# A change to a kernel

A Trainium2 kernel in raw Bass. Each change is traced through the code before it is run; then its result is given, and at the end why.

## The inputs

From the reference program:

~~~python
kernel_name = 'mk_sandwich_d1_jaxref_r8_7fdab2'
_drawn_inputs = setup_inputs
def setup_inputs(seed: int=0):
    np.random.seed(seed)
    _w = jnp.asarray
    def _L0_attn_setup():
        import jax, jax.numpy as jnp
        import numpy as np
        B, T, C, R = (8, 128, 128, 64)
        EPS = 1e-05
        key = jax.random.key(seed)
        ks = jax.random.split(key, 8)
        x = jax.random.normal(ks[0], (B, T, C), dtype=jnp.float32)
        W_attn = jax.random.normal(ks[1], (3 * C, C), dtype=jnp.float32) * 0.02
        W_proj = jax.random.normal(ks[2], (C, C), dtype=jnp.float32) * 0.02
        lora_attn_A = jax.random.normal(ks[3], (C, R), dtype=jnp.float32) * 0.02
        lora_attn_B = jax.random.normal(ks[4], (R, 3 * C), dtype=jnp.float32) * 0.02
        lora_proj_A = jax.random.normal(ks[5], (C, R), dtype=jnp.float32) * 0.02
        lora_proj_B = jax.random.normal(ks[6], (R, C), dtype=jnp.float32) * 0.02
        bn_gamma = jnp.ones((3 * C,), dtype=jnp.float32)
        bn_beta = jnp.zeros((3 * C,), dtype=jnp.float32)
        return {'x': x, 'W_attn': W_attn, 'W_proj': W_proj, 'lora_attn_A': lora_attn_A, 'lora_attn_B': lora_attn_B, 'lora_proj_A': lora_proj_A, 'lora_proj_B': lora_proj_B, 'bn_gamma': bn_gamma, 'bn_beta': bn_beta}
    _L0_attn_in = _L0_attn_setup()
    def _L0_ffn_setup():
        import jax, jax.numpy as jnp
        import numpy as np
        E = 16
        F_C = 2.0
        D = 128
        I = 4 * D
        IS = 2 * D
        B, S = (4, 128)
        key = jax.random.key(seed)
        ks = jax.random.split(key, 8)
        w = 0.02
        return {'hidden_states': jax.random.normal(ks[0], (B, S, D), dtype=jnp.float32), 'gate_w': jax.random.normal(ks[1], (E, D), dtype=jnp.float32) * w, 'Wg': jax.random.normal(ks[2], (E, I, D), dtype=jnp.float32) * w, 'Wu': jax.random.normal(ks[3], (E, I, D), dtype=jnp.float32) * w, 'Wd': jax.random.normal(ks[4], (E, D, I), dtype=jnp.float32) * w, 'Sg': jax.random.normal(ks[5], (IS, D), dtype=jnp.float32) * w, 'Su': jax.random.normal(ks[6], (IS, D), dtype=jnp.float32) * w, 'Sd': jax.random.normal(ks[7], (D, IS), dtype=jnp.float32) * w}
    _L0_ffn_in = _L0_ffn_setup()
    _d = {'L0_attn_x': _L0_attn_in['x'], 'L0_attn_W_attn': _L0_attn_in['W_attn'], 'L0_attn_W_proj': _L0_attn_in['W_proj'], 'L0_attn_lora_attn_A': _L0_attn_in['lora_attn_A'], 'L0_attn_lora_attn_B': _L0_attn_in['lora_attn_B'], 'L0_attn_lora_proj_A': _L0_attn_in['lora_proj_A'], 'L0_attn_lora_proj_B': _L0_attn_in['lora_proj_B'], 'L0_attn_bn_gamma': _L0_attn_in['bn_gamma'], 'L0_attn_bn_beta': _L0_attn_in['bn_beta'], 'L0_ffn_gate_w': _L0_ffn_in['gate_w'], 'L0_ffn_Wg': _L0_ffn_in['Wg'], 'L0_ffn_Wu': _L0_ffn_in['Wu'], 'L0_ffn_Wd': _L0_ffn_in['Wd'], 'L0_ffn_Sg': _L0_ffn_in['Sg'], 'L0_ffn_Su': _L0_ffn_in['Su'], 'L0_ffn_Sd': _L0_ffn_in['Sd']}
    _x0 = _d['L0_attn_x']
    _d['L0_attn_x'] = jax.random.normal(jax.random.fold_in(jax.random.key(seed), 1), (16, 256, 128), dtype=_x0.dtype)
    del _x0
    return _d
def setup_inputs(seed=0):
    import zlib
    import numpy as np
    out = dict(_drawn_inputs(seed))
    spreads = {'L0_attn_bn_gamma': (1.0, 0.2), 'L0_attn_bn_beta': (0.0, 0.1)}
    factors = {}
    for name, (base, spread) in spreads.items():
        noise = np.random.default_rng([zlib.crc32(name.encode()), seed]).standard_normal(out[name].shape)
        drawn = base * np.exp(spread * noise) if base else spread * noise
        out[name] = jnp.asarray(drawn.astype(out[name].dtype))
    for name, factor in factors.items():
        out[name] = (out[name] * factor).astype(out[name].dtype)
    return out
~~~

## The kernel

This version passes the check below. Parts that the changes do not touch are left out, as marked.

~~~python
from contextlib import ExitStack
import concourse.bass as bass
from concourse import mybir
F32 = mybir.dt.float32
BF16 = mybir.dt.bfloat16
F16 = mybir.dt.float16
I32 = mybir.dt.int32
ALU = mybir.AluOpType
ACT = mybir.ActivationFunctionType
AX = mybir.AxisListType.X
P = 128
EPS = 1e-5
MASKED = -1.0e30
ds = bass.ds
def pipeline(eng, body, steps, lo, hi, turn=2):
    for n in range(lo):
        body(n // turn, n % turn)
    with eng.Fori(lo // turn, hi // turn) as h:
        for k in range(turn):
            body(h, k)
    for n in range(hi, steps):
        body(n // turn, n % turn)
def stage(h, k, behind, count, turn=2):
    n = turn * h + k - behind
    if isinstance(n, int) and not 0 <= n < count:
        return None
    return n, h + (k - behind) // turn, (k - behind) % turn
def need(eng, semaphore, value):
    if not isinstance(value, int) or value > 0:
        eng.wait_ge(semaphore, value)
def build(nc, x, low_rank_in, attn_w_in, ffn_w_in, w_experts, out):
    TOK = x.shape[0]
    D = x.shape[1]
    NT = TOK // P
    B = TOK // 256
    R = low_rank_in.shape[0]
    E = w_experts.shape[0]
    CAP = TOK * 2 // E
    NS = CAP // P
    IC = w_experts.shape[2] // (3 * P)
    GU = 2 * IC * P
    SC = (ffn_w_in.shape[1] - E) // (3 * P)
    NG = TOK // 512
# ... lines 44 to 53 left out
    with ExitStack() as ctx:
        def sb(name, shape, dt=F32):
            return ctx.enter_context(nc.sbuf_tensor(name, shape, dt))
        def sem(name):
            return ctx.enter_context(nc.semaphore(name))
        bank = [ctx.enter_context(nc.psum_tensor(f"bank{i}", [P, 512], F32)) for i in range(8)]
        x_sb = sb("x_sb", [P, NT, D])
        xT = sb("xT", [P, TOK])
        ident = sb("ident", [P, P])
        ident16 = sb("ident16", [P, P], BF16)
        causal = sb("causal", [P, 384], BF16)
        ones16 = sb("ones16", [P, P], F16)
        before = sb("before", [P, P], F16)
        differ = sb("differ", [P, P], F16)
        shift = sb("shift", [P, P], F16)
# ... lines 69 to 102 left out
        outw = sb("outw", [P, 2, D])
# ... lines 104 to 115 left out
        probs = sb("probs", [P, 2, 384])
        psums = sb("psums", [P, 2, 2])
        rsums = sb("rsums", [P, 2, 2])
        probsT = sb("probsT", [P, 2, 384])
        f = sb("f", [P, 2, 2, D])
        stat2 = sb("stat2", [P, 2, 4, 6])
# ... lines 122 to 125 left out
        xr = sb("xr", [P, 2, 2, D])
# ... lines 127 to 148 left out
        above_sum = sb("above_sum", [P, E, 32], F16)
        equal_sum = sb("equal_sum", [P, E, 32], F16)
        equal_taken = sb("equal_taken", [P, E, 32], F16)
        wanted = sb("wanted", [P, E])
        equal_before = sb("equal_before", [P, E])
        wanted_here = sb("wanted_here", [P, E])
        chunk_base = sb("chunk_base", [P, E], F16)
        rank_steps = sb("rank_steps", [P, E, 33], F16)
        first_rank = sb("first_rank", [P, E])
# ... lines 158 to 161 left out
        idx_in = sb("idx_in", [P, 4, NS], I32)
        idx_out = sb("idx_out", [P, 4, NS], I32)
# ... lines 164 to 172 left out
        weight = sb("weight", [P, 4, NS])
# ... lines 174 to 176 left out
        hid = sb("hid", [P, 2, IC, CAP])
        eo = sb("eo", [P, 2, NS, D])
# ... lines 179 to 204 left out
        exp_done = sem("exp_done")
        rsums_done = sem("rsums_done")
        probs_turned = sem("probs_turned")
        probsT_ready = sem("probsT_ready")
# ... lines 209 to 211 left out
        f_done = sem("f_done")
        f_ready = sem("f_ready")
        f_stats = sem("f_stats")
# ... lines 215 to 220 left out
        xr_ready = sem("xr_ready")
        xr_stored = [sem(f"xr_stored{i}") for i in range(2)]
        xr_turned = sem("xr_turned")
        xrT_ready = sem("xrT_ready")
# ... lines 225 to 236 left out
        sh_up_done = sem("sh_up_done")
        sh_gelu = sem("sh_gelu")
        sh_up = sem("sh_up")
# ... lines 240 to 243 left out
        rank_dve = sem("rank_dve")
# ... lines 245 to 257 left out
        kept = sem("kept")
        gate_done = sem("gate_done")
        up_done = sem("up_done")
# ... lines 261 to 266 stand in the diff
        fin_step = sem("fin_step")
        fin_var = sem("fin_var")
        fin_pow = sem("fin_pow")
# ... lines 270 to 275 left out
        A_STEPS, A_LO, A_HI = B + 6, 8, B - 2
# ... lines 277 to 284 left out
        def _(sp):
            for g in range(NG):
# ... lines 287 to 296 left out
            def body(h, k):
                if s := stage(h, k, -1, B):
                    load_now(s[0], s[2])
                if s := stage(h, k, 4, B):
                    n, _, kk = s
                    sp.wait_ge(xr_ready, n + 1)
                    sp.dma_start(table_v[:, ds(2 * n, 2), 0:D], xr[:, kk, :, :]).then_inc(xr_stored[kk], 16)
                if s := stage(h, k, 5, B):
                    n, _, kk = s
                    sp.wait_ge(xrT_ready, n + 1)
                    sp.dma_start(xT[:, ds(256 * n, 256)], xrT[:, kk, :]).then_inc(xrT_kept[kk], 16)
            sp.wait_ge(xT_ready, NG)
# ... lines 309 to 349 left out
        def _(pool):
# ... lines 351 to 398 left out
            step(nc.gpsimd.iota(slot_col[:], pattern=[[P, NS], [0, 32]], base=0, channel_multiplier=1,
# ... lines 400 to 402 left out
            nc.gpsimd.memset(rank_steps[:, :, 32:33], 1.0).then_inc(consts_ready, 1)
            def body(h, k):
                if s := stage(h, k, 2, B + 2):
                    n, _, kk = s
                    pool.wait_ge(norm_var, n + 1)
                    need(pool, xr_ready, n - 2)
                    nc.gpsimd.tensor_tensor(rstd2[:, kk, :], veps2[:, kk, :], neg_half[:, :],
                                            ALU.pow).then_inc(norm_pow, 1)
            pipeline(pool, body, A_STEPS, A_LO, A_HI)
            with pool.Fori(0, NG // 2) as h:
                for k in range(2):
                    g = 2 * h + k
                    for c in range(SC):
                        pool.wait_ge(sh_gelu, SC * g + c + 1)
                        pool.wait_ge(sh_up, SC * g + c + 1)
                        nc.gpsimd.tensor_tensor(shid[:, k, c, :], sgelu[:, c, :], sup[:, c, :],
                                                ALU.mult).then_inc(sh_hid, 1)
            def gather(s):
                n, _, k4 = s
                k = k4 % 2
# ... lines 423 to 425 left out
                need(pool, kept, n - 1)
                pool.sem_inc(pool_waited, 1)
                for t in range(NS):
                    nc.gpsimd.indirect_dma_start(
                        out=xg[:, k, t, :], out_offset=None, in_=table[:, :],
                        in_offset=bass.IndirectOffsetOnAxis(ap=idx_in[:, k4, t:t + 1], axis=0)).then_inc(gathered[k], 16)
            def scatter(s):
                n, h, k4 = s
# ... lines 434 to 446 stand in the diff
            def experts(h, k):
                if s := stage(h, k, -2, E, E_TURN):
                    gather(s)
                if s := stage(h, k, 1, E, E_TURN):
                    scatter(s)
            for b in range(2):
                pool.wait_ge(xr_stored[b], 16 * (B // 2))
            gather((0, 0, 0))
            gather((1, 0, 1))
            pipeline(pool, experts, E + 1, E_LO, E_HI, E_TURN)
            def last(h, k):
                if s := stage(h, k, 0, NG):
                    g, _, kk = s
# ... lines 460 to 463 left out
                if s := stage(h, k, 1, NG):
# ... lines 465 to 467 left out
                    nc.gpsimd.tensor_tensor(x_sb[:, t, :], x_sb[:, t, :], acc_sb[:, t, :],
                                            ALU.add).then_inc(fin_ready_pool, 1)
            pipeline(pool, last, NG + 1, 2, NG)
        @block.tensor
        def _(pe):
            pe.wait_ge(consts_ready, 1)
            def prepare():
                pe.wait_ge(attn_loaded, 16 * 2)
                nc.tensor.matmul(bank[3][:, 0:384], ident[:, :], wa[:, :], start=True, stop=False)
                nc.tensor.matmul(bank[3][:, 0:384], aat[:, :], ab[:, :], start=False, stop=True).then_inc(prep_pe, 1)
                nc.tensor.matmul(bank[4][:, 0:D], ident[:, :], wp[:, :], start=True, stop=False)
                nc.tensor.matmul(bank[4][:, 0:D], pat[:, :], pb[:, :], start=False, stop=True).then_inc(prep_pe, 1)
                pe.wait_ge(prep_act, 2)
                for j in range(3):
                    last = nc.tensor.transpose(bank[5][:, j * P:(j + 1) * P], wm_raw[:, j * D:(j + 1) * D], ident[:, :])
                last.then_inc(prep_pe, 1)
                nc.tensor.transpose(bank[6][:, 0:P], wmp[:, :], ident[:, :]).then_inc(prep_pe, 1)
                pe.wait_ge(prep_act, 4)
                for j in range(3):
                    last = nc.tensor.transpose(bank[3][:, j * P:(j + 1) * P], wmT[:, j * D:(j + 1) * D], ident[:, :])
                last.then_inc(prep_pe, 1)
                nc.tensor.matmul(bank[4][:, 0:D], wp[:, :], wmpT[:, :], start=True, stop=True).then_inc(prep_pe, 1)
            def turn(h, k):
                if s := stage(h, k, 0, NG):
# ... lines 492 to 495 left out
                    for j in range(4):
                        last = nc.tensor.transpose(bank[k][:, j * P:(j + 1) * P], xn[:, k, j, 0:D], ident[:, :])
                    last.then_inc(ln1_turned, 1)
                    first = isinstance(g, int) and g == 0
                    final = isinstance(g, int) and g == NG - 1
                    for j in range(4):
                        last = nc.tensor.matmul(bank[2][:, 0:D + 1], xn[:, k, j, 0:D], xn[:, k, j, :],
                                                start=first and j == 0, stop=final and j == 3)
                    last.then_inc(ln1_used, 1)
                    if isinstance(g, int) and g == 1:
                        prepare()
            pipeline(pe, turn, NG, 2, NG - 2)
            pe.wait_ge(fold_dve, 1)
            nc.tensor.matmul(bank[3][:, 0:384], gram[:, 0:D], wmT[:, :], start=True, stop=True).then_inc(fold_pe, 1)
            for j in range(3):
                last = nc.tensor.matmul(bank[4][:, j:j + 1], wmT[:, j * D:(j + 1) * D], gram[:, D:D + 1],
                                        start=True, stop=True)
            last.then_inc(fold_pe, 1)
            pe.wait_ge(fold_dve, 2)
            for j in range(3):
                last = nc.tensor.matmul(bank[5][:, j:j + 1], wgram[:, j * D:(j + 1) * D], ones[:, 0:1],
                                        start=True, stop=True)
            last.then_inc(fold_pe, 1)
# ... lines 519 to 525 left out
            pe.wait_ge(xT_ready, NG)
            pe.wait_ge(ffn_loaded, 16)
            def body(h, k):
                s0, s1, s2 = stage(h, k, 0, B), stage(h, k, 1, B), stage(h, k, 2, B)
                if s0:
                    n, _, kk = s0
                    sp_bank = bank[1 + kk]
                    need(pe, exp_done, 2 * (n - 1))
                    nc.tensor.matmul(sp_bank[:, 0:384], ident16[:, :], causal[:, :], start=True, stop=False)
                    pe.wait_ge(z_copied, n + 1)
# ... lines 536 to 556 stand in the diff
                    pe.wait_ge(vals_copied, n + 1)
                    need(pe, f_ready, 2 * n)
                    nc.tensor.matmul(bank[5][:, 0:P], probsT[:, kk, 0:P], vals[:, kk, 0:P], start=True, stop=True)
                    nc.tensor.matmul(bank[5][:, P:256], probsT[:, kk, P:256], vals[:, kk, 0:P],
# ... lines 561 to 566 stand in the diff
                    need(pe, vals_copied, n)
                    for j in range(2):
# ... lines 569 to 576 stand in the diff
                    for j in range(2):
                        last = nc.tensor.matmul(bank[7][:, ds(2 * E * n + E * j, E)], xrT[:, kk, j * P:(j + 1) * P],
                                                gate[:, :], start=True, stop=True)
                    last.then_inc(logits_done, 1)
            def turn_queries(n):
                need(pe, z_copied, n)
                nc.tensor.matmul(bank[0][:, 0:256], mix[:, :], xT[:, ds(256 * n, 256)],
                                 start=True, stop=True).then_inc(z_done, 1)
            turn_queries(0)
            pipeline(pe, body, A_STEPS, A_LO, A_HI)
            pe.wait_ge(soft_dve, 5)
            for a in range(4):
                last = nc.tensor.transpose(bank[0][:, a * P:(a + 1) * P],
                                           score[:, 8 * a:8 * a + 8, :].rearrange("p t e -> p (t e)"), ident[:, :])
            last.then_inc(score_turned, 1)
            for b in range(2):
                pe.wait_ge(xrT_kept[b], 16 * (B // 2))
            pe.wait_ge(consts_ready, 2)
            def shared(h, k):
                s0, s1 = stage(h, k, 0, NG), stage(h, k, 1, NG)
                def out_half(a):
                    if s1:
                        g, _, kk = s1
                        if a == 0:
                            pe.wait_ge(sh_hid, SC * (g + 1))
                            need(pe, sh_out_copied, g)
                        for j in range(2 * a, 2 * a + 2):
                            for c in range(SC):
                                last = nc.tensor.matmul(bank[5][:, j * D:(j + 1) * D],
                                                        shid[:, kk, c, j * P:(j + 1) * P], sd[:, c, :],
                                                        start=c == 0, stop=c == SC - 1)
                        if a == 1:
                            last.then_inc(sh_out_done, 1)
                def sum_counts(c):
                    if s0 and not (isinstance(s0[0], int) and SC * s0[0] + c >= DIGITS):
                        pe.wait_ge(counted, SC * s0[0] + c + 1)
                        nc.tensor.matmul(bank[6][:, 0:7], same_expert[:, :], count[:, :],
                                         start=True, stop=True).then_inc(counts_summed, 1)
                for c in range(SC):
                    if s0 and isinstance(s0[0], int) and SC * s0[0] + c == DIGITS:
                        pe.wait_ge(rank_dve, 1)
                        nc.tensor.transpose(bank[0][:, 0:E], least_wide[0:E, :], ident[0:E, 0:E]).then_inc(rank_pe, 1)
                    if s0:
                        g = s0[0]
                        cols = ds(512 * g, 512)
                        need(pe, sh_gelu, SC * (g - 1) + c + 1)
                        nc.tensor.matmul(bank[1 + c][:, :], sg[:, c * P:(c + 1) * P], xT[:, cols],
                                         start=True, stop=True).then_inc(sh_gate_done, 1)
                        need(pe, sh_up, SC * (g - 1) + c + 1)
                        nc.tensor.matmul(bank[3 + c][:, :], su[:, c * P:(c + 1) * P], xT[:, cols],
# ... lines 627 to 647 stand in the diff
                n, _, k = s
                pe.wait_ge(started_ready, n + 1)
                need(pe, idx_step, PER_IDX * n)
                for t in range(NS):
                    last = nc.tensor.matmul(bank[0][:, t * 33:t * 33 + 33], started[:, k % 2, t * P:(t + 1) * P],
                                            rank_steps[:, ds(n, 1), :].rearrange("p a j -> p (a j)"),
                                            start=True, stop=True)
                last.then_inc(looked_up, 1)
            def turn_tokens(s):
                n, h, k = s
                pe.wait_ge(gathered[k % 2], 16 * NS * (2 * h + k // 2 + 1))
                need(pe, xgT_lo_ready, n)
                for t in range(NS):
                    last = nc.tensor.transpose(bank[1][:, t * P:(t + 1) * P], xg[:, k % 2, t, 0:D], ident[:, :])
                last.then_inc(xg_turned, 1)
# ... lines 663 to 667 left out
            def gate_up(s, c):
                n, _, k = s
# ... lines 670 to 678 left out
            def down(s):
                n, h, k4 = s
                k = k4 % 2
                pe.wait_ge(down_loaded[k], 16 * (2 * h + k4 // 2 + 1))
# ... lines 683 to 692 stand in the diff
                    gate_up(this, 0)
                if s := stage(h, k, 1, E, E_TURN):
                    down(s)
                if this:
                    gate_up(this, 1)
                if s := stage(h, k, -1, E, E_TURN):
# ... lines 699 to 701 left out
                if s := stage(h, k, -3, E, E_TURN):
# ... lines 703 to 708 left out
            pipeline(pe, experts, E + 1, E_LO, E_HI, E_TURN)
        @block.scalar
        def _(act):
# ... lines 712 to 726 left out
            def first_norm(h, k):
                if s := stage(h, k, 0, NG):
                    g, _, kk = s
# ... lines 730 to 735 left out
                if s := stage(h, k, 1, NG):
                    g, _, kk = s
                    act.wait_ge(ln1_turned, g + 1)
                    nc.scalar.activation(xT[:, ds(512 * g, 512)], bank[kk][:, :], ACT.Copy).then_inc(xT_ready, 1)
                    if isinstance(g, int) and g == 1:
                        prepare()
            pipeline(act, first_norm, NG + 1, 4, NG)
            def body(h, k):
                s0 = stage(h, k, 0, B)
                if s := stage(h, k, 1, B):
                    n, _, kk = s
# ... lines 747 to 752 stand in the diff
                    need(act, logits_done, n - 1)
                    need(act, xrT_kept[kk], 16 * hh)
                    nc.scalar.activation(xrT[:, kk, :], bank[6][:, 0:256], ACT.Copy).then_inc(xrT_ready, 1)
                if s0:
                    n, _, kk = s0
                    act.wait_ge(max_step, PER_MAX * (n + 1))
                    need(act, probs_turned, n - 1)
                    need(act, rsums_done, n - 1)
                    for j, (lo, hi) in enumerate(((0, P), (P, 384))):
                        nc.scalar.activation(probs[:, kk, lo:hi], bank[1 + kk][:, lo:hi], ACT.Exp,
                                             bias=nbias[:, kk, j:j + 1], scale=SCALE,
                                             accum_out=psums[:, kk, j:j + 1]).then_inc(exp_done, 1)
# ... lines 765 to 772 stand in the diff
                    need(act, xr_turned, n - 1)
                    need(act, xr_stored[kk], 16 * hh)
                    for j in range(2):
                        last = nc.scalar.activation(
                            xr[:, kk, j, :], x_sb[:, ds(2 * n + j, 1), :].rearrange("p a d -> p (a d)"),
                            ACT.Identity, bias=shift2[:, kk, j:j + 1], scale=rstd2[:, 1 - kk, 2 + j:3 + j])
                    last.then_inc(xr_ready, 1)
            def copy_queries(n, k):
                act.wait_ge(z_done, n + 1)
                need(act, scores_done, n - 1)
                nc.scalar.activation(zT[:, k, :], bank[0][:, 0:256], ACT.Identity,
                                     bias=mix_bias[:, 0:1]).then_inc(z_copied, 1)
            copy_queries(0, 0)
            pipeline(act, body, A_STEPS, A_LO, A_HI)
# ... lines 787 to 790 left out
            def shared(h, k):
                if s := stage(h, k, 0, NG):
                    g = s[0]
                    for c in range(SC):
                        act.wait_ge(sh_gate_done, SC * g + c + 1)
                        need(act, sh_hid, SC * (g - 1) + c + 1)
                        nc.scalar.activation(sgelu[:, c, :], bank[1 + c][:, :], ACT.Gelu).then_inc(sh_gelu, 1)
                        act.wait_ge(sh_up_done, SC * g + c + 1)
                        nc.scalar.activation(sup[:, c, :], bank[3 + c][:, :], ACT.Copy).then_inc(sh_up, 1)
                if s := stage(h, k, 1, NG):
                    g, hh, kk = s
                    act.wait_ge(sh_out_done, g + 1)
# ... lines 803 to 809 stand in the diff
                act.wait_ge(gu_loaded[k], 16 * (2 * h + k4 // 2 + 1))
                need(act, up_done, IC * (n - 1))
                nc.scalar.activation(w_gu_hi[:, k, :], w_gu[:, k, :], ACT.Copy, scale=W_UP).then_inc(gu_hi_ready, 1)
            def tokens_hi(s):
                n, _, k = s
# ... lines 815 to 817 left out
            def experts(h, k):
                this, following = stage(h, k, 0, E, E_TURN), stage(h, k, -1, E, E_TURN)
# ... lines 820 to 829 left out
                if following:
                    tokens_hi(following)
                gelus(2)
# ... lines 833 to 840 stand in the diff
                g, _, kk = stage(h, k, 0, NG)
                act.wait_ge(fin_shift, g + 1)
                for i in range(4):
# ... lines 844 to 846 left out
            pipeline(act, last_norm, NG, 2, NG)
        @block.vector
        def _(dve):
            nc.vector.memset(xn[:, :, :, D:D + 1], 1.0).then_inc(ln1_step, 1)
            nc.vector.memset(stat2[:, :, :, :], 1.0).then_inc(ln1_step, 1)
            LN1 = 8
            def stats(h, j, k):
                g = 4 * h + j
                dve.wait_ge(x_loaded[j], 16 * (h + 1))
                for i in range(4):
                    nc.vector.bn_stats(stat[:, k, i, :],
# ... lines 858 to 863 left out
                nc.vector.tensor_scalar(veps[:, k, :], mv[:, k, :, 1], EPS, None, ALU.add).then_inc(ln1_var, 1)
            def norm(g, k):
                dve.wait_ge(ln1_rstd, g + 1)
                need(dve, ln1_done_act, 2 * (g - 1))
                nc.vector.scalar_tensor_tensor(out=shiftm[:, k, :], in0=mv[:, k, :, 0], scalar=-1.0, in1=rstd[:, k, :],
                                               op0=ALU.mult, op1=ALU.mult).then_inc(ln1_shift, 1)
                need(dve, ln1_used, g - 1)
                for i in range(2):
                    nc.vector.tensor_scalar(xn[:, k, i, 0:D],
                                            x_sb[:, ds(4 * g + i, 1), :].rearrange("p a d -> p (a d)"),
                                            mv[:, k, i, 0:1], rstd[:, k, i:i + 1], ALU.subtract,
                                            ALU.mult).then_inc(ln1_done, 1)
# ... lines 876 to 884 left out
            dve.wait_ge(ln1_used, NG)
            nc.vector.tensor_scalar(gram[:, :], bank[2][:, 0:D + 1], 1.0 / TOK, None, ALU.mult).then_inc(fold_dve, 1)
            dve.wait_ge(fold_pe, 2)
            dve.wait_ge(prep_act, 6)
            nc.vector.tensor_tensor(wgram[:, :], bank[3][:, 0:384], wmT[:, :], ALU.mult).then_inc(fold_dve, 1)
            nc.vector.tensor_copy(bn[:, 0, :], bank[4][:, 0:3]).then_inc(fold_dve, 1)
            dve.wait_ge(fold_dve, 3)
            nc.vector.tensor_tensor(bn[:, 1, :], bn[:, 0, :], bn[:, 0, :], ALU.mult).then_inc(fold_dve, 1)
# ... lines 893 to 898 left out
            nc.vector.tensor_scalar(bn[:, 4, :], bn[:, 2, :], EPS, None, ALU.add).then_inc(fold_dve, 1)
            dve.wait_ge(fold_pow, 1)
            nc.vector.tensor_tensor(bn[:, 6, :], bn[:, 5, :], gamma[:, :], ALU.mult).then_inc(fold_dve, 1)
            dve.wait_ge(fold_dve, 8)
            nc.vector.tensor_tensor(bn[:, 1, :], bn[:, 0, :], bn[:, 6, :], ALU.mult).then_inc(fold_dve, 1)
            dve.wait_ge(fold_dve, 9)
            nc.vector.tensor_tensor(bn[:, 7, :], beta[:, :], bn[:, 1, :], ALU.subtract).then_inc(fold_dve, 1)
            for j in range(3):
                nc.vector.tensor_scalar(wns[:, j, :], wn[:, j, :], bn[:, 6, j:j + 1], None, ALU.mult).then_inc(fold_dve, 1)
# ... lines 908 to 915 left out
            nc.vector.tensor_reduce(outw_mean[:, :], outw_raw[:, :, :], AX, ALU.add).then_inc(fold_mean, 1)
            dve.wait_ge(fold_mean, 1)
            nc.vector.scalar_tensor_tensor(out=outw[:, :, :], in0=outw_mean[:, :].unsqueeze(2).to_broadcast([P, 2, D]),
                                           scalar=-1.0 / D, in1=outw_raw[:, :, :],
                                           op0=ALU.mult, op1=ALU.add).then_inc(fold_dve, 1)
            dve.wait_ge(fold_dve, 19)
            def body(h, k):
                if s := stage(h, k, 1, B):
                    n, _, kk = s
                    dve.wait_ge(exp_done, 2 * n + 2)
                    need(dve, f_ready, 2 * (n - 1))
                    nc.vector.reciprocal(rsums[:, kk, :], psums[:, kk, :]).then_inc(rsums_done, 1)
                if s := stage(h, k, 0, B):
                    n, _, kk = s
                    dve.wait_ge(scores_done, n + 1)
                    for j, (lo, hi) in enumerate(((0, P), (P, 384))):
                        nc.vector.tensor_reduce(top[:, kk, j:j + 1], bank[1 + kk][:, lo:hi], AX,
# ... lines 933 to 938 stand in the diff
                    need(dve, xr_ready, n - 1)
                    nc.vector.scalar_tensor_tensor(out=shift2[:, kk, :], in0=mv2[:, 1 - kk, 2:4, 0], scalar=-1.0,
                                                   in1=rstd2[:, 1 - kk, 2:4], op0=ALU.mult,
                                                   op1=ALU.mult).then_inc(shift_ready, 1)
                if s := stage(h, k, 3, B):
                    n, _, kk = s
                    dve.wait_ge(norm_pow, n + 1)
                    for j in range(2):
                        xt = x_sb[:, ds(2 * n + j, 1), :].rearrange("p a d -> p (a d)")
                        nc.vector.scalar_tensor_tensor(out=xt, in0=f[:, kk, j, :], scalar=rstd2[:, kk, j:j + 1],
                                                       in1=xt, op0=ALU.mult, op1=ALU.add).then_inc(x2_ready, 1)
                    for j in range(2):
                        dve.wait_ge(x2_ready, 2 * n + 1 + j)
# ... lines 952 to 968 stand in the diff
                        dve.wait_ge(f_stats, 2 * n + 2)
                    if not isinstance(n, int) or 0 < n <= B:
                        dve.wait_ge(x2_stats, 2 * n)
                    dve.sem_inc(dve_waited, 1)
                    for j in range(4):
                        nc.vector.bn_aggr(mv2[:, kk, j, :], stat2[:, kk, j, :]).then_inc(norm_aggr, 1)
                    dve.wait_ge(norm_aggr, 4 * n + 4)
                    nc.vector.tensor_scalar(veps2[:, kk, :], mv2[:, kk, :, 1], EPS, None, ALU.add).then_inc(norm_var, 1)
            pipeline(dve, body, A_STEPS, A_LO, A_HI)
            dve.wait_ge(logits_done, B)
# ... lines 979 to 984 left out
            nc.vector.tensor_reduce(rsum[:, :], logit[:, :, :], AX, ALU.add).then_inc(soft_dve, 1)
# ... lines 986 to 988 left out
            nc.vector.tensor_tensor(score[:, :, :], logit[:, :, :], rinv[:, :].unsqueeze(2).to_broadcast([P, NT, E]),
                                    ALU.mult).then_inc(soft_dve, 1)
# ... lines 991 to 998 left out
            nc.vector.memset(count[:, 3:7], float(CAP)).then_inc(search_step, 1)
# ... lines 1000 to 1011 left out
            def search(i, k, side):
                dve.wait_ge(search_step, FIRST + PER * i)
                for j in range(3):
                    last = nc.vector.tensor_scalar(hits[:, j, :], by_expert[:, :], cand[:, k, j:j + 1].bitcast(F32), None,
                                                   ALU.is_ge, ALU.add, accum_out=count[:, j:j + 1])
                last.then_inc(counted, 1)
# ... lines 1018 to 1021 left out
                nc.vector.tensor_scalar(enough[:, :], bank[6][:, 0:7], float(CAP), None,
                                        ALU.is_ge, ALU.add, accum_out=four_plus_digit[:, :]).then_inc(search_step, 1)
# ... lines 1024 to 1035 left out
            def ranks():
                nc.vector.tensor_copy(least_wide[0:E, :],
                                      cand[0:E, 1, 0:1].bitcast(F32).to_broadcast([E, P])).then_inc(rank_dve, 1)
                dve.wait_ge(rank_pe, 1)
                nc.vector.tensor_copy(least[:, :], bank[0][:, 0:E]).then_inc(rank_dve, 1)
                dve.wait_ge(rank_dve, 2)
# ... lines 1042 to 1044 left out
                nc.vector.tensor_tensor(above[:, :, :], ch, lw, ALU.is_gt).then_inc(rank_dve, 1)
                nc.vector.tensor_tensor(equal[:, :, :], ch, lw, ALU.is_equal).then_inc(rank_dve, 1)
                def flat(a):
                    return a[:, :, :].rearrange("p e j -> p (e j)")
                for i, (src, dst) in enumerate(((above, above_sum), (equal, equal_sum))):
                    dve.wait_ge(rank_dve, 3 + i)
# ... lines 1051 to 1070 stand in the diff
                n, _, k = s
                need(dve, looked_up, n - 1)
                nc.vector.tensor_scalar(started[:, k % 2, :], slot_row[:, :], first_rank[:, ds(n, 1)], None,
                                        ALU.is_ge).then_inc(started_ready, 1)
            def index(s):
                n, h, k4 = s
                dve.wait_ge(looked_up, n + 1)
                lk = bank[0][:, 0:NS * 33].rearrange("p (t j) -> p t j", j=33)
                nc.vector.tensor_tensor(passed[:, :, :], lk[:, :, 0:32], slot_col[:, :, :], ALU.is_le).then_inc(idx_step, 1)
                dve.wait_ge(idx_step, PER_IDX * n + 1)
                nc.vector.tensor_reduce(passed_sum[:, :], passed[:, :, :], AX, ALU.add).then_inc(idx_step, 1)
                dve.wait_ge(idx_step, PER_IDX * n + 2)
                nc.vector.scalar_tensor_tensor(out=idx_f[:, :], in0=lk[:, :, 32], scalar=32.0, in1=passed_sum[:, :],
                                               op0=ALU.mult, op1=ALU.add).then_inc(idx_step, 1)
                dve.wait_ge(idx_step, PER_IDX * n + 3)
                nc.vector.tensor_scalar(idx_in[:, k4, :], idx_f[:, :], -32.0, None, ALU.add).then_inc(idx_step, 1)
            def keep_scores(s):
                n, h, k4 = s
                dve.wait_ge(gathered[k4 % 2], 16 * NS * (2 * h + k4 // 2 + 1))
                need(dve, eo_scaled, 2 * (n - 3))
                nc.vector.tensor_scalar(weight[:, k4, :].unsqueeze(2), xg[:, k4 % 2, :, ds(D + n, 1)], 1.0 / W_UP, None,
                                        ALU.mult).then_inc(kept, 1)
            def weights_lo(s):
                n, _, k4 = s
                k = k4 % 2
                dve.wait_ge(gu_hi_ready, n + 1)
                need(dve, up_done, IC * (n - 1))
                nc.vector.scalar_tensor_tensor(out=w_gu_lo[:, k, :], in0=w_gu[:, k, :], scalar=W_UP,
                                               in1=w_gu_hi[:, k, :], op0=ALU.mult,
                                               op1=ALU.subtract).then_inc(gu_lo_ready, 1)
            def tokens_lo(s):
                n, _, k4 = s
                k = k4 % 2
                dve.wait_ge(xgT_hi_ready, n + 1)
                need(dve, up_done, IC * (n - 1))
                nc.vector.tensor_tensor(xgT_lo[:, k, :], bank[1][:, :], xgT_hi[:, k, :],
                                        ALU.subtract).then_inc(xgT_lo_ready, 1)
# ... lines 1108 to 1113 stand in the diff
                nc.vector.tensor_copy(idx_out[:, k4, :], idx_in[:, k4, :]).then_inc(eo_scaled, 1)
                nc.vector.tensor_tensor(eo[:, k, :, :], bank[6 + k][:, :].rearrange("p (t d) -> p t d", d=D),
                                        weight[:, k4, :].unsqueeze(2).to_broadcast([P, NS, D]),
                                        ALU.mult).then_inc(eo_scaled, 1)
            def experts(h, k):
                this, following = stage(h, k, 0, E, E_TURN), stage(h, k, -1, E, E_TURN)
                later = stage(h, k, -3, E, E_TURN)
                def hidden(c):
                    if this:
                        n, _, kk = this
                        if c == 0:
                            need(dve, eo_done, n - 1)
                        dve.wait_ge(gelu_done, IC * n + c + 1)
                        dve.wait_ge(up_done, IC * n + c + 1)
                        nc.vector.tensor_tensor(hid[:, kk % 2, c, :], gelu[:, c % 2, :], bank[4 + c % 2][:, :],
                                                ALU.mult).then_inc(hid_done, 1)
# ... lines 1130 to 1134 left out
                if s := stage(h, k, 1, E, E_TURN):
# ... lines 1136 to 1217 left out
~~~

## The check

Each version is built for the chip and then run in the instruction-level simulator with its race detector on. The run must end, and the outputs must be finite and agree with the reference within bounds. A version can fail by a data race, a semaphore race, a deadlock, NaN or inf, wrong values, a read of memory that it has not written, or a refusal by the build. The simulator fills memory that was never written with NaN and refuses most reads of bytes that still belong to an earlier tile. The race detector takes semaphore waits and drains, with what follows from them, as order. Queue order serves between TensorE's matmuls and transposes, except in the row-tile case below; on another engine it does not order a compute instruction's write after an earlier compute instruction's read, whatever the distance. It also counts as data races, when nothing orders them, two engines on one PSUM bank and 32-partition quadrant, reads included; two matmuls from different row tiles of one tiling mode into one bank and quadrant; and two Pool instructions in which different Q7 cores both read or both write the same 16 partitions, the cores being counted from each operand's start partition. A wait on an engine's compute instruction covers its earlier compute instructions. Most reads of SBUF or PSUM bytes last written under another tensor's name are refused, padding included.

## Change 1, to the kernel above

~~~diff
--- before.py
+++ after.py
@@ -261,6 +261,8 @@
         gelu_done = sem("gelu_done")
         hid_done = sem("hid_done")
         eo_done = sem("eo_done")
+        tail_done = sem("tail_done")
+        tail_scaled = sem("tail_scaled")
         eo_scaled = sem("eo_scaled")
         scattered = [sem(f"scattered{i}") for i in range(2)]
         sum_loaded = [sem(f"sum_loaded{i}") for i in range(4)]
@@ -434,13 +436,17 @@
                 k, pair = k4 % 2, 2 * h + k4 // 2
                 for g in range(2):
                     pool.wait_ge(sh_stored[g], 16 * (NG // 2))
-                pool.wait_ge(eo_scaled, 2 * (n + 1))
+                tail = isinstance(n, int) and n == E - 1
+                if not tail:
+                    pool.wait_ge(eo_scaled, 2 * (n + 1))
                 if k == 0:
                     need(pool, scattered[1], 16 * NS * pair)
                 else:
                     pool.wait_ge(scattered[0], 16 * NS * (pair + 1))
                 pool.sem_inc(pool_waited, 1)
                 for t in range(NS):
+                    if tail:
+                        pool.wait_ge(tail_scaled, t + 2)
                     nc.gpsimd.indirect_dma_start(
                         out=acc[:, :], out_offset=bass.IndirectOffsetOnAxis(ap=idx_out[:, k4, t:t + 1], axis=0),
                         in_=eo[:, k, t, :], in_offset=None, compute_op=ALU.add).then_inc(scattered[k], 16)
@@ -536,21 +542,6 @@
                     nc.tensor.matmul(sp_bank[:, 0:P], zT[:, kk, 0:P], xT[:, ds(256 * n, P)], start=False, stop=False)
                     nc.tensor.matmul(sp_bank[:, P:384], zT[:, kk, P:256], xT[:, ds(256 * n, 256)],
                                      start=False, stop=True).then_inc(scores_done, 1)
-                if s1:
-                    n, _, kk = s1
-                    pe.wait_ge(exp_done, 2 * n + 2)
-                    need(pe, probsT_ready, n)
-                    for j in range(3):
-                        last = nc.tensor.transpose(bank[3][:, j * P:(j + 1) * P], probs[:, kk, j * P:(j + 1) * P],
-                                                   ident[:, :])
-                    last.then_inc(probs_turned, 1)
-                if s := stage(h, k, 5, B):
-                    n, _, kk = s
-                    pe.wait_ge(xr_ready, n + 1)
-                    need(pe, xrT_ready, n)
-                    for j in range(2):
-                        last = nc.tensor.transpose(bank[6][:, j * P:(j + 1) * P], xr[:, kk, j, :], ident[:, :])
-                    last.then_inc(xr_turned, 1)
                 if s2:
                     n, _, kk = s2
                     pe.wait_ge(probsT_ready, n + 1)
@@ -561,6 +552,23 @@
                                      start=True, stop=False)
                     nc.tensor.matmul(bank[5][:, P:256], probsT[:, kk, 256:384], vals[:, kk, P:256],
                                      start=False, stop=True).then_inc(f_done, 1)
+                if s1:
+                    n, _, kk = s1
+                    pe.wait_ge(exp_done, 2 * n + 2)
+                    need(pe, probsT_ready, n)
+                    for j in range(3):
+                        last = nc.tensor.transpose(bank[3][:, j * P:(j + 1) * P], probs[:, kk, j * P:(j + 1) * P],
+                                                   ident[:, :])
+                    last.then_inc(probs_turned, 1)
+                if s := stage(h, k, -1, B):
+                    turn_queries(s[0])
+                if s := stage(h, k, 5, B):
+                    n, _, kk = s
+                    pe.wait_ge(xr_ready, n + 1)
+                    need(pe, xrT_ready, n)
+                    for j in range(2):
+                        last = nc.tensor.transpose(bank[6][:, j * P:(j + 1) * P], xr[:, kk, j, :], ident[:, :])
+                    last.then_inc(xr_turned, 1)
                 if s0:
                     n, hh, kk = s0
                     pe.wait_ge(xT_now_loaded[kk], 16 * (hh + 1))
@@ -569,8 +577,6 @@
                         last = nc.tensor.matmul(bank[4][:, j * P:(j + 1) * P], xT_now[:, kk, j * P:(j + 1) * P],
                                                 outw[:, 0, :], start=True, stop=True)
                     last.then_inc(vals_done, 1)
-                if s := stage(h, k, -1, B):
-                    turn_queries(s[0])
                 if s := stage(h, k, 5, B):
                     n, _, kk = s
                     pe.wait_ge(xrT_ready, n + 1)
@@ -627,21 +633,22 @@
                                          start=True, stop=True).then_inc(sh_up_done, 1)
                     sum_counts(c)
                     out_half(c)
-            pipeline(pe, shared, NG + 1, 4, NG - 2)
+            pipeline(pe, shared, NG, 4, NG - 2)
             pe.wait_ge(rank_dve, 6)
             for i, a in enumerate((above_sum, equal_sum)):
-                nc.tensor.matmul(bank[3][:, i * E:(i + 1) * E], before[:, :], a[:, :, 31], start=True, stop=True)
-            nc.tensor.matmul(bank[4][:, 0:E], ones16[:, :], above_sum[:, :, 31],
+                nc.tensor.matmul(bank[7][:, i * E:(i + 1) * E], before[:, :], a[:, :, 31], start=True, stop=True)
+            nc.tensor.matmul(bank[7][:, 2 * E:3 * E], ones16[:, :], above_sum[:, :, 31],
                              start=True, stop=True).then_inc(rank_pe, 1)
             pe.wait_ge(rank_dve, 11)
             base_wide = chunk_base[:, :].unsqueeze(2).to_broadcast([P, E, 32])
             for i, a in enumerate((above_sum[:, :, :], equal_taken[:, :, :], base_wide)):
-                last = nc.tensor.matmul(bank[2][:, :].rearrange("p (e j) -> p e j", j=32), differ[:, :], a,
+                last = nc.tensor.matmul(bank[0][:, :].rearrange("p (e j) -> p e j", j=32), differ[:, :], a,
                                         start=i == 0, stop=i == 2)
             last.then_inc(rank_pe, 1)
             for i, a in enumerate((above_sum[:, :, 31], equal_taken[:, :, 31], chunk_base[:, :])):
-                last = nc.tensor.matmul(bank[1][:, 0:E], shift[:, :], a, start=i == 0, stop=i == 2)
+                last = nc.tensor.matmul(bank[6][:, 0:E], shift[:, :], a, start=i == 0, stop=i == 2)
             last.then_inc(rank_pe, 1)
+            shared(NG // 2, 0)
             pe.wait_ge(rank_dve, 12)
             pe.wait_ge(rank_act, 1)
             def look_up(s):
@@ -683,10 +690,15 @@
                 pe.wait_ge(hid_done, IC * (n + 1))
                 need(pe, eo_scaled, 2 * (n - 1))
                 for t in range(NS):
+                    tail = isinstance(n, int) and n == E - 1
+                    made = bank[2 + t][:, 0:D] if tail else bank[6 + k][:, t * D:(t + 1) * D]
                     for c in range(IC):
-                        last = nc.tensor.matmul(bank[6 + k][:, t * D:(t + 1) * D], hid[:, k, c, t * P:(t + 1) * P],
+                        last = nc.tensor.matmul(made, hid[:, k, c, t * P:(t + 1) * P],
                                                 w_down[:, k, c * P:(c + 1) * P], start=c == 0, stop=c == IC - 1)
-                last.then_inc(eo_done, 1)
+                    if tail:
+                        last.then_inc(tail_done, 1)
+                if not tail:
+                    last.then_inc(eo_done, 1)
             def experts(h, k):
                 this = stage(h, k, 0, E, E_TURN)
                 if this:
@@ -747,6 +759,8 @@
                     act.wait_ge(probs_turned, n + 1)
                     need(act, f_done, n - 1)
                     nc.scalar.activation(probsT[:, kk, :], bank[3][:, 0:384], ACT.Copy).then_inc(probsT_ready, 1)
+                if s := stage(h, k, -1, B):
+                    copy_queries(s[0], s[2])
                 if s := stage(h, k, 5, B):
                     n, hh, kk = s
                     act.wait_ge(xr_turned, n + 1)
@@ -765,8 +779,6 @@
                     act.wait_ge(vals_done, n + 1)
                     need(act, f_done, n - 1)
                     nc.scalar.activation(vals[:, kk, :], bank[4][:, 0:256], ACT.Copy).then_inc(vals_copied, 1)
-                if s := stage(h, k, -1, B):
-                    copy_queries(s[0], s[2])
                 if s := stage(h, k, 4, B):
                     n, hh, kk = s
                     act.wait_ge(shift_ready, n + 1)
@@ -803,7 +815,7 @@
                     need(act, sh_stored[kk], 16 * hh)
                     nc.scalar.activation(sout[:, kk, :, :], bank[5][:, :].rearrange("p (j d) -> p j d", d=D),
                                          ACT.Copy).then_inc(sh_out_copied, 1)
-            pipeline(act, shared, NG + 1, 4, NG)
+            pipeline(act, shared, NG, 4, NG)
             def weights_hi(s):
                 n, h, k4 = s
                 k = k4 % 2
@@ -833,8 +845,9 @@
                 gelus(3)
             weights_hi((0, 0, 0))
             act.wait_ge(rank_pe, 3)
-            nc.scalar.activation(rank_steps[:, :, 0:32], bank[2][:, :].rearrange("p (e j) -> p e j", j=32),
+            nc.scalar.activation(rank_steps[:, :, 0:32], bank[0][:, :].rearrange("p (e j) -> p e j", j=32),
                                  ACT.Copy).then_inc(rank_act, 1)
+            shared(NG // 2, 0)
             tokens_hi((0, 0, 0))
             pipeline(act, experts, E, E_LO, E_HI, E_TURN)
             def last_norm(h, k):
@@ -933,6 +946,17 @@
                                                 ALU.max).then_inc(max_step, 1)
                     dve.wait_ge(max_step, PER_MAX * n + 2)
                     nc.vector.tensor_scalar(nbias[:, kk, :], top[:, kk, :], -SCALE, None, ALU.mult).then_inc(max_step, 1)
+                if s := stage(h, k, 2, B):
+                    n, _, kk = s
+                    dve.wait_ge(f_done, n + 1)
+                    dve.wait_ge(rsums_done, n + 1)
+                    for j in range(2):
+                        nc.vector.scalar_tensor_tensor(
+                            out=f[:, kk, j, :], in0=bank[5][:, j * D:(j + 1) * D], scalar=rsums[:, kk, j:j + 1],
+                            in1=outw[:, 1, :], op0=ALU.mult, op1=ALU.add).then_inc(f_ready, 1)
+                    for j in range(2):
+                        dve.wait_ge(f_ready, 2 * n + 1 + j)
+                        nc.vector.bn_stats(stat2[:, kk, j, :], f[:, kk, j, :]).then_inc(f_stats, 1)
                 if s := stage(h, k, 4, B):
                     n, _, kk = s
                     dve.wait_ge(norm_pow, n + 2)
@@ -952,17 +976,6 @@
                         dve.sem_inc(dve_waited, 1)
                         nc.vector.bn_stats(stat2[:, 1 - kk, 2 + j, :],
                                            x_sb[:, ds(2 * n + j, 1), :].rearrange("p a d -> p (a d)")).then_inc(x2_stats, 1)
-                if s := stage(h, k, 2, B):
-                    n, _, kk = s
-                    dve.wait_ge(f_done, n + 1)
-                    dve.wait_ge(rsums_done, n + 1)
-                    for j in range(2):
-                        nc.vector.scalar_tensor_tensor(
-                            out=f[:, kk, j, :], in0=bank[5][:, j * D:(j + 1) * D], scalar=rsums[:, kk, j:j + 1],
-                            in1=outw[:, 1, :], op0=ALU.mult, op1=ALU.add).then_inc(f_ready, 1)
-                    for j in range(2):
-                        dve.wait_ge(f_ready, 2 * n + 1 + j)
-                        nc.vector.bn_stats(stat2[:, kk, j, :], f[:, kk, j, :]).then_inc(f_stats, 1)
                 if s := stage(h, k, 2, B + 2):
                     n, _, kk = s
                     if not isinstance(n, int) or n < B:
@@ -1051,20 +1064,20 @@
                     nc.vector.tensor_tensor_scan(flat(dst), flat(scan_keep), flat(src), 0.0,
                                                  ALU.mult, ALU.add).then_inc(rank_dve, 1)
                 dve.wait_ge(rank_pe, 2)
-                nc.vector.tensor_scalar(wanted[:, :], bank[4][:, 0:E], -1.0, float(CAP), ALU.mult,
+                nc.vector.tensor_scalar(wanted[:, :], bank[7][:, 2 * E:3 * E], -1.0, float(CAP), ALU.mult,
                                         ALU.add).then_inc(rank_dve, 1)
                 dve.wait_ge(rank_dve, 7)
-                nc.vector.tensor_tensor(equal_before[:, :], bank[3][:, E:2 * E], wanted[:, :], ALU.min).then_inc(rank_dve, 1)
+                nc.vector.tensor_tensor(equal_before[:, :], bank[7][:, E:2 * E], wanted[:, :], ALU.min).then_inc(rank_dve, 1)
                 dve.wait_ge(rank_dve, 8)
                 nc.vector.tensor_tensor(wanted_here[:, :], wanted[:, :], equal_before[:, :],
                                         ALU.subtract).then_inc(rank_dve, 1)
-                nc.vector.tensor_tensor(chunk_base[:, :], bank[3][:, 0:E], equal_before[:, :], ALU.add).then_inc(rank_dve, 1)
+                nc.vector.tensor_tensor(chunk_base[:, :], bank[7][:, 0:E], equal_before[:, :], ALU.add).then_inc(rank_dve, 1)
                 dve.wait_ge(rank_dve, 9)
                 nc.vector.tensor_tensor(equal_taken[:, :, :], equal_sum[:, :, :],
                                         wanted_here[:, :].unsqueeze(2).to_broadcast([P, E, 32]),
                                         ALU.min).then_inc(rank_dve, 1)
                 dve.wait_ge(rank_pe, 4)
-                nc.vector.tensor_copy(first_rank[:, :], bank[1][:, 0:E]).then_inc(rank_dve, 1)
+                nc.vector.tensor_copy(first_rank[:, :], bank[6][:, 0:E]).then_inc(rank_dve, 1)
                 dve.wait_ge(rank_dve, 12)
             ranks()
             def start_slots(s):
@@ -1108,6 +1121,15 @@
             def scale_out(s):
                 n, h, k4 = s
                 k = k4 % 2
+                if isinstance(n, int) and n == E - 1:
+                    dve.wait_ge(scattered[k], 16 * NS * (E // 2 - 1))
+                    nc.vector.tensor_copy(idx_out[:, k4, :], idx_in[:, k4, :]).then_inc(tail_scaled, 1)
+                    for t in range(NS):
+                        dve.wait_ge(tail_done, t + 1)
+                        dve.wait_ge(kept, E)
+                        nc.vector.tensor_scalar(eo[:, k, t, :], bank[2 + t][:, 0:D],
+                                                weight[:, k4, t:t + 1], None, ALU.mult).then_inc(tail_scaled, 1)
+                    return
                 dve.wait_ge(eo_done, n + 1)
                 dve.wait_ge(kept, n + 1)
                 need(dve, scattered[k], 16 * NS * (2 * h + k4 // 2))
~~~

### Trace

1. Hunks in order.
- Two new semaphores, `tail_done` and `tail_scaled`.
- Pool `scatter`: for n = E-1, one wait on `tail_scaled` per t replaces the `eo_scaled` wait.
- PE `body`: order becomes scores, PV (bank 5), probs transposes (bank 3), `turn_queries` (bank 0), xr transposes (bank 6), vals (bank 4), logits (bank 7).
- PE `shared` is cut to NG steps. Rank sums move to bank 7, the differ sum to bank 0 and the shift sum to bank 6. Then `shared(NG // 2, 0)` runs.
- PE `down`: the last expert goes to banks 2 to 5 with `tail_done`.
- Act: `copy_queries` comes earlier; `shared` is cut, and its last step follows the `rank_steps` copy, which now reads bank 0.
- DVE: the f block moves before stage 4; rank reads move to banks 7 and 6; `scale_out` gets a tail branch.

Sizes: TOK=4096, NT=32, B=16, E=16, CAP=512, NS=4, IC=4, SC=2, NG=8.

2. Is n a Python int at the tail on all three engines? PE and Pool print `E + 1` steps; step 16 is after the loop for any hi up to 16. `stage(h,k,1)` there gives n=15, k4=3, k=1. DVE's pipeline call is left out; its printed stage-1 use has the same form. Scatter: h=3, pair=7. The branches agree.

3. Tail counts. PE increments `tail_done` to 1..4. DVE raises `tail_scaled` to 1 with `idx_out`, then 2..5 with the eo chunks. Scatter t waits `t + 2`, that is 2, 3, 4, 5, so chunk t and the index are both ready. Remaining visible waits on the old semaphores are `dve.wait_ge(eo_done, n + 1)`, now at most 15, `pool.wait_ge(eo_scaled, 2 * (n + 1))`, now at most 30, `need(dve, eo_done, n - 1)`, at most 14, `need(pe, eo_scaled, 2 * (n - 1))`, at most 28, and keep_scores, at most 24. `eo_done` reaches 15 and `eo_scaled` 30. No starvation.

4. Is the tail's `idx_out` copy ordered, since `kept` is now waited after it? It reads `idx_in[:, 3, :]`, written by DVE `index`. The gather used that index, and `keep_scores(15)` has waited `gathered[1]` on DVE before, since `kept` must reach E on that same queue; so the index write is behind it. WAR on `idx_out[:, 3]` and `eo[:, 1]`: `scattered[k]` at 16·4·7 = 448 covers experts 1 to 13 on k=1, the same number as 2h+k4//2 = 7. `weight` is read after `kept, E`. The scalar is a [P,1] column, the input one PSUM tensor, the output SBUF, all legal.

5. Banks 2 to 5 for the tail: can a gate or up read still be running? `hid_done` ≥ 64 is waited by PE. The last `hid` multiply waited `gelu_done` and `up_done` and itself reads bank 4 or 5. So every expert read of those banks is finished. During the tail, DVE reads bank 2+t while PE writes a later bank; `last_norm` shows no PSUM operand. No collision.

6. Attention cycle check, step m. PE scores(m) needs exp(m-2) and z copy(m), the latter Act step m-1. PV(m-2) needs probsT(m-2), Act step m-1, vals(m-2), Act step m-2, and f(m-3), DVE step m-1. Transposes(m-1) need exp(m-1). `turn_queries(m+1)` needs copy(m). xr transposes(m-5) need xr(m-5), Act step m-1. Logits(m-5) need the Act step m xrT copy. Act reaches that after probsT(m-1), which PE has turned, and copy(m+1), whose z PE issued before the xr transposes. No back edge.
First trip: step 0 does scores(0), `turn_queries(1)`, vals(0); Act copies z(1), then exp(0) after DVE's max. Middle m=10: PE's dependencies lie at step 9 or earlier, except that logits(5) need the Act step 10 xrT copy. Last: m=15 gives n=16 for stage -1, so none; after that only drains remain.

7. Buffers under that order. copy(m+1) writes zT parity m+1, last read by scores(m-1); `need(act, scores_done, n - 1)` is m, which covers it. Bank 0: `z_copied` ≥ m+1. Bank 3: `probsT_ready`. Bank 5: `f_ready` ≥ 2(m-2). probsT: `f_done` ≥ m-2 closes the PV(m-3) read. vals: `f_done` ≥ m-1 comes from the PV already issued.

8. DVE f moved up. f(m-2) needs `f_done` m-1, from PE step m, and `rsums_done`, from this queue's previous step. f's slot was read by x2(m-4) at step m-1, and `dve.wait_ge(x2_ready, 2 * n + 1 + j)` closed both reads. stat2[kk, 0:2] was read by aggr(m-4), closed by `dve.wait_ge(norm_aggr, 4 * n + 4)`. x2(m-3) uses f of the other parity, waited through `f_ready` last step. mv2: shift at step m-1 reads it and aggr at step m writes it; the x2_ready waits after that shift cover it, also at m=19 through those of step 18.

9. Rank banks. Bank 7 held logits. PE writes it after `rank_dve, 6`, behind DVE's softmax, which needs all the logits (a left-out part, but DVE's `logit` chain precedes `ranks`). Three `start=True` matmuls use columns 0:16, 16:32, 32:48, each complete in itself, so the bit clearing the Trainium skill's PSUM page states does no harm. DVE reads after `rank_pe, 2`; the columns match.
Bank 0 last held `least_wide`, read by rank_dve 2; PE waits 11. Act reads after `rank_pe, 3`; look_up overwrites after `rank_act, 1`. Bank 6 counts were read in the search, before rank_dve 11; `first_rank` is read after `rank_pe, 4`, and down(0) waits `hid_done`, later on DVE.

10. Deferred `shared(4, 0)`: s0 has n=8, None; s1 is n=7, hh=3, kk=1. `sum_counts` does nothing. PE waits sh_hid 16 and sh_out_copied 7; Act waits sh_out_done 8 and sh_stored[1] 48. Act's rank copy needs rank_pe 3, issued by PE before `shared(4,0)`. DVE ranks do not need the shared output. No cycle here.

11. Does an expert write to bank 5 overtake Act's last `sout` read? Formerly `rank_act` came after that copy and covered it; now it comes before. On Act, though, `tokens_hi((0, 0, 0))` follows `shared(NG // 2, 0)`. The up matmuls for expert 0 consume `xgT_hi`/`xgT_lo`; their waits are left out, but `xgT_lo` follows `xgT_hi_ready` on DVE, so any wait for those operands covers the copy. Banks 1 to 4: `sh_hid` 16 implies the last sgelu and sup reads.

12. `weights_hi((0,0,0))` now precedes the last `sout` copy on Act. If SP issued that first load after the last store, a cycle would form; SP's lines 309 to 349 are left out, so no finding rests on this.

13. No printed line yields a fault. The riskiest access is expert 0's bank 5 write after the moved `sout` copy, closed by `tokens_hi((0, 0, 0))` standing behind that copy on Act. The residual doubt is the unseen SP order. The forecast is a pass.

Verdict before the run: it passes the check (chance of passing: 80 in 100).

### Result

The version passed the check.

## Why change 1 passed

A near version failed with a data race:

~~~text
PsumBankConflict: PSUM bank conflict (core 0): PE WRITE(bank3) and the earlier Activation READ(bank3) both use PSUM bank 3, partitions 0-31, and nothing orders them: the earlier instruction is Activation instruction #199 and engine PE is only synchronized with Activation instructions through #197.
Prior Instruction I-3283 : ACT Activation wait:S[sh_up_done]>=R[Activation_tmp_3277] out=[dt.float32@sup_set:[[1024, 128], [1, 512]]] in=[dt.float32@bank3_set:[[512, 128], [1, 512]], 0, 1, 0] func=ActivationFunctionType.Copy  update:S[sh_up]++1
[cut]
~~~

From that version to this one (the hunks that bear on the fault; 2 others are left out):

~~~diff
--- before.py
+++ after.py
@@ -637,15 +637,15 @@
             pe.wait_ge(rank_dve, 6)
             for i, a in enumerate((above_sum, equal_sum)):
-                nc.tensor.matmul(bank[3][:, i * E:(i + 1) * E], before[:, :], a[:, :, 31], start=True, stop=True)
-            nc.tensor.matmul(bank[4][:, 0:E], ones16[:, :], above_sum[:, :, 31],
+                nc.tensor.matmul(bank[7][:, i * E:(i + 1) * E], before[:, :], a[:, :, 31], start=True, stop=True)
+            nc.tensor.matmul(bank[7][:, 2 * E:3 * E], ones16[:, :], above_sum[:, :, 31],
                              start=True, stop=True).then_inc(rank_pe, 1)
             pe.wait_ge(rank_dve, 11)
             base_wide = chunk_base[:, :].unsqueeze(2).to_broadcast([P, E, 32])
             for i, a in enumerate((above_sum[:, :, :], equal_taken[:, :, :], base_wide)):
-                last = nc.tensor.matmul(bank[2][:, :].rearrange("p (e j) -> p e j", j=32), differ[:, :], a,
+                last = nc.tensor.matmul(bank[0][:, :].rearrange("p (e j) -> p e j", j=32), differ[:, :], a,
                                         start=i == 0, stop=i == 2)
             last.then_inc(rank_pe, 1)
             for i, a in enumerate((above_sum[:, :, 31], equal_taken[:, :, 31], chunk_base[:, :])):
-                last = nc.tensor.matmul(bank[1][:, 0:E], shift[:, :], a, start=i == 0, stop=i == 2)
+                last = nc.tensor.matmul(bank[6][:, 0:E], shift[:, :], a, start=i == 0, stop=i == 2)
             last.then_inc(rank_pe, 1)
             shared(NG // 2, 0)
@@ -844,5 +846,5 @@
             weights_hi((0, 0, 0))
             act.wait_ge(rank_pe, 3)
-            nc.scalar.activation(rank_steps[:, :, 0:32], bank[2][:, :].rearrange("p (e j) -> p e j", j=32),
+            nc.scalar.activation(rank_steps[:, :, 0:32], bank[0][:, :].rearrange("p (e j) -> p e j", j=32),
                                  ACT.Copy).then_inc(rank_act, 1)
             shared(NG // 2, 0)
@@ -1063,12 +1065,12 @@
                                                  ALU.mult, ALU.add).then_inc(rank_dve, 1)
                 dve.wait_ge(rank_pe, 2)
-                nc.vector.tensor_scalar(wanted[:, :], bank[4][:, 0:E], -1.0, float(CAP), ALU.mult,
+                nc.vector.tensor_scalar(wanted[:, :], bank[7][:, 2 * E:3 * E], -1.0, float(CAP), ALU.mult,
                                         ALU.add).then_inc(rank_dve, 1)
                 dve.wait_ge(rank_dve, 7)
-                nc.vector.tensor_tensor(equal_before[:, :], bank[3][:, E:2 * E], wanted[:, :], ALU.min).then_inc(rank_dve, 1)
+                nc.vector.tensor_tensor(equal_before[:, :], bank[7][:, E:2 * E], wanted[:, :], ALU.min).then_inc(rank_dve, 1)
                 dve.wait_ge(rank_dve, 8)
                 nc.vector.tensor_tensor(wanted_here[:, :], wanted[:, :], equal_before[:, :],
                                         ALU.subtract).then_inc(rank_dve, 1)
-                nc.vector.tensor_tensor(chunk_base[:, :], bank[3][:, 0:E], equal_before[:, :], ALU.add).then_inc(rank_dve, 1)
+                nc.vector.tensor_tensor(chunk_base[:, :], bank[7][:, 0:E], equal_before[:, :], ALU.add).then_inc(rank_dve, 1)
                 dve.wait_ge(rank_dve, 9)
                 nc.vector.tensor_tensor(equal_taken[:, :, :], equal_sum[:, :, :],
@@ -1076,5 +1078,5 @@
                                         ALU.min).then_inc(rank_dve, 1)
                 dve.wait_ge(rank_pe, 4)
-                nc.vector.tensor_copy(first_rank[:, :], bank[1][:, 0:E]).then_inc(rank_dve, 1)
+                nc.vector.tensor_copy(first_rank[:, :], bank[6][:, 0:E]).then_inc(rank_dve, 1)
                 dve.wait_ge(rank_dve, 12)
             ranks()
~~~

The easiest place to break was the point where the last shared step was deferred. In the kernel before the change `pipeline(pe, shared, NG + 1, 4, NG - 2)` ended in `out_half`, whose `pe.wait_ge(sh_hid, SC * (g + 1))` reached 16 before the rank sums. Pool raises `sh_hid` only after `sh_gelu` and `sh_up`, so that wait put Activation's last reads of banks 1 to 4 before PE's rank writes.

Now `shared(NG // 2, 0)` stands after the rank sums, and `pe.wait_ge(rank_dve, 6)` says nothing of those Activation reads. The near version still wrote `bank[3][:, i * E:(i + 1) * E]` there. The message pairs a PE write of bank 3 with the `sh_up` copy, Activation #199, while PE is synchronized only through #197. Likely #199 is group 7's first `sup` copy, #198 the `sgelu` activation before it and #197 the `sout` copy of group 5, which `need(pe, sh_out_copied, g)` covers at g = 6.

This version uses bank 7, bank 0 and bank 6 instead. Their last earlier readers are DVE instructions ahead of `rank_dve` 6 or 11 (for bank 7 the softmax, whose read is in left-out lines), so the existing waits order them. The deciding rule, one PSUM bank and quadrant for two engines only when ordered, is in the check's text and the message. The Trainium skill's PSUM page states the same collision for the chip. That the old banks 2 and 1 were equally exposed is likely; not run.

The trace in hindsight. The forecast was right. Step 9 decided it: it names the former reader of banks 7, 0 and 6 and the `rank_dve` wait that covers each. Step 11 gives the other half, "`sh_hid` 16 implies the last sgelu and sup reads", but the trace does not say that the deferral removed this wait from before the rank sums, and it calls bank 5 the riskiest access.

Steps 2, 5, 9, 11 and 12 touch left-out lines: DVE's pipeline call, the gate and up code, the softmax chain, `tokens_hi` with the expert waits, and SP's load order. The result settles step 12's doubt for this program: no cycle formed. It also shows the checker found bank 5 ordered.

To carry over. When a loop's last step is moved behind other work, list the waits that step carried and check every PSUM bank the overtaking work writes against the readers those waits used to cover.
